# A change to a kernel

A Trainium2 kernel in raw Bass. Each change is traced through the code before it is run; then its result is given, and at the end why.

## The inputs

The reference program's inputs, by name, type and shape:

~~~text
L0_attn_x: float32 [2, 1024, 128]
L0_attn_W_qkv_v: float32 [32, 128]
L0_attn_W_qkv_u: float32 [384, 32]
L0_attn_W_o_v: float32 [32, 128]
L0_attn_W_o_u: float32 [128, 32]
L0_ffn_gate_w: float32 [128, 32]
L0_ffn_shared_gate_w: float32 [128, 256]
L0_ffn_shared_up_w: float32 [128, 256]
L0_ffn_shared_down_w: float32 [256, 128]
L0_ffn_routed_gate_w: float32 [32, 128, 256]
L0_ffn_routed_up_w: float32 [32, 128, 256]
L0_ffn_routed_down_w: float32 [32, 256, 128]
~~~

## The kernel

This version passes the check below. Parts that the changes do not touch are left out, as marked.

~~~python
from contextlib import ExitStack
import concourse.bass as bass
from concourse import mybir
F32 = mybir.dt.float32
BF16 = mybir.dt.bfloat16
I32 = mybir.dt.int32
U32 = mybir.dt.uint32
ALU = mybir.AluOpType
ACT = mybir.ActivationFunctionType
AX_X = mybir.AxisListType.X
P = 128
BANK = 512
TILES = 16
QUADS = TILES // 4
TOKENS = TILES * P
EXPERTS = 32
INNER = 256
WROW = 3 * INNER
SLOT_TILES = (TOKENS + EXPERTS * (P - 1)) // P
LAST_TILES = SLOT_TILES // 8 * 8
ROW = P + 4
NOWHERE = 4 * TOKENS
EPS = 1e-5
RSQRT_SEED = 0x5F3759DF
NEWTON_STEPS = 3
HEADS = 16
HD = 8
SEQ = 1024
GH = 4
GROUPS = 2 * HEADS // GH
UNITS = 2 * GROUPS
CHUNKS = SEQ // P
QW = 512
STEPS = CHUNKS * GH
AHEAD = 6
MBLOCKS = GH * QW // P
Q_OF_K = (3, 2, 1)
MROW = 96
SCALE = float(HD) ** -0.5
class Tally:
    def __init__(self, sem):
        self.sem, self.base, self.n = sem, 0, 0
    def done(self, ins):
        ins.then_inc(self.sem, 1)
        self.n += 1
        return self.base + self.n
ORDER = [(1, m) for m in range(AHEAD, MBLOCKS)] + [(2, m) for m in range(AHEAD)]
MAXIMA = [ORDER[2 * c:2 * c + 2] for c in range(CHUNKS)]
def ring_signals(n, j, r):
    tiles_per_ffn = len(range(r % 4, SLOT_TILES, 4))
    return 16 * n * tiles_per_ffn + 4 * (j - r % 4)
def at_least(eng, sem, value):
    if not isinstance(value, int) or value > 0:
        eng.wait_ge(sem, value)
def build(nc, x_in, w_qkv_v, w_qkv_ut, w_o_v, w_o_ut, gate_w, sh_gate, sh_up, sh_down, r_gate, r_up, r_down, out):
    x_view = x_in.rearrange("b (t p) h -> p (b t) h", p=P)
    out_view = out.rearrange("b (t p) h -> p (b t) h", p=P)
    with ExitStack() as ctx:
        def sb(name, shape, dt=F32):
            return ctx.enter_context(nc.sbuf_tensor(name, shape, dt))
        def sem(name):
            return ctx.enter_context(nc.semaphore(name))
        rows_dram = [nc.dram_tensor(f"rows{n}", (SLOT_TILES * P, ROW), F32, kind="Internal").ap() for n in range(2)]
        y_dram = [nc.dram_tensor(f"y{n}", (TOKENS, P), F32, kind="Internal").ap() for n in range(2)]
        q_dram = nc.dram_tensor("q_parts", (3, 2 * P // GH, GH * SEQ), BF16, kind="Internal").ap()
        k_dram = nc.dram_tensor("k_parts", (3, 2 * P, SEQ), BF16, kind="Internal").ap()
        pair = [ctx.enter_context(nc.psum_tensor(f"pair{i}", [P, 2 * BANK], F32)) for i in range(2)]
        bank = [pair[i // 2][:, i % 2 * BANK:(i % 2 + 1) * BANK] for i in range(4)]
        bank += [ctx.enter_context(nc.psum_tensor(f"bank{i}", [P, BANK], F32))[:, :] for i in range(4, 8)]
        w_exp = sb("w_exp", [P, EXPERTS * WROW])
        w_sh = sb("w_sh", [P, WROW])
        gate_sb = sb("gate_sb", [P, EXPERTS])
        wv_sb = sb("wv_sb", [32, P])
        wut_sb = sb("wut_sb", [32, 3 * P])
# ... lines 75 to 84 left out
        before = sb("before", [P, P], BF16)
        onesb = sb("onesb", [P, P], BF16)
        iota_i = sb("iota_i", [P, EXPERTS], I32)
        rev = sb("rev", [P, EXPERTS])
        slot_tile_i = sb("slot_tile_i", [P, 1], I32)
        slot_tile = sb("slot_tile", [P, 1])
        zeros = sb("zeros", [P, EXPERTS])
        empty_row = sb("empty_row", [P, ROW])
        stats = sb("stats", [P, TILES, 6])
# ... lines 94 to 102 left out
        score = sb("score", [P, TILES])
        count_i = sb("count_i", [P, EXPERTS], I32)
        slots_of = sb("slots_of", [P, EXPERTS])
        slots_to = sb("slots_to", [P, EXPERTS])
        base_e = sb("base_e", [P, EXPERTS])
        below = sb("below", [P, EXPERTS])
        eid = sb("eid", [P, 1])
        slot_f = sb("slot_f", [P, TILES])
        slot_i = sb("slot_i", [P, TILES], I32)
        woff = sb("woff", [1, P], I32)
        xe = [sb(f"xe{i}", [P, ROW]) for i in range(4)]
        xeT = [sb(f"xeT{i}", [P, P]) for i in range(2)]
# ... lines 115 to 125 left out
        flat2 = arena2[:, :, :, :, :].rearrange("p a c h d -> p (a c h d)")
        hit = flat2[:, 0:512].rearrange("p (t e) -> p t e", e=EXPERTS)
        cand = flat2[:, 512:1024].rearrange("p (t e) -> p t e", e=EXPERTS)
        place = flat2[:, 1024:1536].rearrange("p (t e) -> p t e", e=EXPERTS)
        onehot = flat2[:, 1536:1792].bitcast(BF16)
        onehot3 = onehot.rearrange("p (t e) -> p t e", e=EXPERTS)
        v_grp = [arena2[:, i] for i in range(2)]
        v_all = sb("v_all", [P, GROUPS, CHUNKS * GH * (HD + 1)])
# ... lines 134 to 217 left out
        quad = lambda g: slice(4 * g, 4 * g + 4)
        part_stores = lambda i: 1 if i // 2 % 2 else 3
        score_bank = lambda i, final: bank[(4, 5, 0, 1)[i % 4] if final else 4 + i % 2]
        v_bank = lambda i: bank[(2, 3, 6, 7)[i]]
        values_src = lambda i: v_bank(i).rearrange("p (c g h d) -> p g c h d", c=4, g=HEADS // GH, h=GH)
# ... lines 223 to 225 left out
        def _(sp):
            for g in range(QUADS):
                sp.dma_start(xres[:, quad(g), :], x_view[:, quad(g), :]).then_inc(x_loaded[g], 16)
            for dst, src in ((gate_sb[:, :], gate_w), (w_sh[:, 0:INNER], sh_gate), (w_sh[:, INNER:2 * INNER], sh_up),
                             (w_sh[:, 2 * INNER:].rearrange("p (c h) -> p c h", c=2), sh_down.rearrange("(c p) h -> p c h", p=P)),
                             (wv_sb[:, :], w_qkv_v), (wut_sb[:, :], w_qkv_ut), (wov_sb[:, :], w_o_v), (wout_sb[:, :], w_o_ut)):
                sp.dma_start(dst, src).then_inc(small_loaded, 16)
            sp.wait_ge(consts_ready, 1)
            def prefill(n):
                sp.dma_start(rows_dram[n].rearrange("(j p) r -> p j r", p=P),
                             empty_row[:, :].unsqueeze(1).broadcast_to([P, SLOT_TILES, ROW])).then_inc(prefilled[n], 16)
            prefill(0)
            w3 = w_exp[:, :].rearrange("p (e w) -> p e w", w=WROW)
            step = EXPERTS // 4
            for e in range(0, EXPERTS, step):
                sp.dma_start(w3[:, e:e + step, 0:INNER], r_gate[e:e + step].rearrange("e h i -> h e i")).then_inc(experts_loaded, 16)
                sp.dma_start(w3[:, e:e + step, INNER:2 * INNER], r_up[e:e + step].rearrange("e h i -> h e i")).then_inc(experts_loaded, 16)
# ... lines 243 to 245 left out
            def ffn(n):
                sp.wait_ge(scattered, 16 * TILES * (n + 1))
                def load(j, r):
                    at_least(sp, xeT_ps, n * SLOT_TILES + j - 3)
                    at_least(sp, ids_done, n * SLOT_TILES + j - 3)
                    sp.dma_start(xe[r][:, :], rows_dram[n][bass.ds(j * P, P), :]).then_inc(xe_loaded[r], 16)
                for r in range(4):
                    load(r, r)
                with sp.Fori(1, SLOT_TILES // 4) as k:
                    for r in range(4):
                        load(4 * k + r, r)
                for j in range(SLOT_TILES // 4 * 4, SLOT_TILES):
                    load(j, j % 4)
                for i in range(4):
# ... lines 260 to 263 left out
            def attention():
                def store_parts(i):
                    b, half = i // 4, i % 2
                    sp.wait_ge(part2_sb, i + 1)
                    if i // 2 % 2:
                        sp.dma_start(k_dram[:, b * P:(b + 1) * P, half * QW:(half + 1) * QW].rearrange("c p t -> p c t"),
                                     part_sb[i % 4]).then_inc(parts_stored[i % 4], 16)
                    else:
                        for c in range(3):
                            dst = q_dram[c, b * P // GH:(b + 1) * P // GH, half * GH * QW:(half + 1) * GH * QW]
                            sp.dma_start(dst.rearrange("r (h t) -> r h t", t=QW), part_sb[i % 4][:, c, :])\
                                .then_inc(parts_stored[i % 4], 16)
                def load_stacks(g, r):
                    row = 0
                    for part, n in enumerate(Q_OF_K):
                        rows = slice(row, row + n * HD)
                        row += n * HD
                        q = q_dram[0:n, bass.ds(g * HD, HD), :]
                        k = k_dram[part, bass.ds(g * GH * HD, GH * HD), :].rearrange("(d h) t -> d (h t)", h=GH)
                        sp.dma_start(q_stack[r][rows, :, :, :].rearrange("p a h t -> p (a h t)"), q).then_inc(stack_loaded[r], 16)
                        sp.dma_start(k_stack[r][rows, :, :].rearrange("p h t -> p (h t)"),
                                     k.unsqueeze(0).broadcast_to([n, HD, GH * SEQ])).then_inc(stack_loaded[r], 16)
                def load_m(u):
                    half, r = u[1] % 2, u[1] // 2 % 2
                    sp.wait_ge(mT_ready, u[0] + 1)
                    for c in range(3):
                        dst = q_stack[r][MROW + c:MROW + c + 1, half, :, :].rearrange("o h t -> o (h t)")
                        src = mT[c * MBLOCKS:(c + 1) * MBLOCKS, :]
                        sp.dma_start(dst, src).then_inc(m_loaded[half], 16)
                for i in range(4):
                    store_parts(i)
                sp.wait_ge(stacks_cleared, 1)
                for i in range(4):
                    sp.wait_ge(parts_stored[i], 16 * part_stores(i))
                load_stacks(0, 0)
                load_stacks(1, 1)
                for i in range(4, 8):
                    store_parts(i)
                for i in range(4):
                    sp.wait_ge(parts_stored[i], 32 * part_stores(i))
                load_m((0, 0))
                with sp.Fori(0, GROUPS // 2 - 1) as k:
                    for s in range(4):
                        load_m((4 * k + s + 1, s + 1))
                        if s % 2:
                            sp.wait_ge(pv_done, CHUNKS * (4 * k + s + 1))
                            load_stacks(2 * k + s // 2 + 2, s // 2)
                for s in range(3):
                    load_m((UNITS - 4 + s + 1, s + 1))
# ... lines 313 to 321 left out
        def _(pool):
# ... lines 323 to 331 left out
            nc.gpsimd.iota(slot_tile_i[:, :], pattern=[[0, 1]], base=0, channel_multiplier=1)
            w = own.done(nc.gpsimd.iota(iota_i[:, :], pattern=[[-1, EXPERTS]], base=EXPERTS, channel_multiplier=0))
            pool.wait_ge(pool_own, w)
            nc.gpsimd.affine_select(out=identf[:, :], in_=identf[:, :], compare_op=ALU.not_equal, fill=1.0,
# ... lines 336 to 350 left out
            def ffn(n):
                pool.wait_ge(prefilled[n], 16)
                for t in range(TILES):
                    if t % 4 == 0:
                        pool.wait_ge(slots_ready, n * QUADS + t // 4 + 1)
                    nc.gpsimd.indirect_dma_start(
                        rows_dram[n], bass.IndirectOffsetOnAxis(slot_i[:, t:t + 1].bitcast(U32), 0),
                        xn[:, t, :], None).then_inc(scattered, 16)
                def store(j, r):
                    pool.wait_ge(y_done, n * SLOT_TILES + j + 1)
                    pool.sem_inc(stores_begun, 1)
                    nc.gpsimd.indirect_dma_start(
                        y_dram[n], bass.IndirectOffsetOnAxis(slot_token[:, r:r + 1].bitcast(U32), 0),
                        yb[r % 4][:, :], None, bounds_check=TOKENS - 1, oob_is_err=False).then_inc(y_stored[r % 4], 16)
                with pool.Fori(0, SLOT_TILES // 8) as k:
                    for r in range(8):
                        store(8 * k + r, r)
                for j in range(LAST_TILES, SLOT_TILES):
                    store(j, j % 8)
            def attention():
                pool.wait_ge(xn_ready, QUADS + 1)
                nc.gpsimd.memset(mpart[:, :, :], 0.0)
                for i in range(2):
                    last = nc.gpsimd.memset(arena2[:, i], 0.0)
                pool.wait_ge(pool_own, own.done(last))
                def values(g, r):
                    src = v_all[:, bass.ds(g, 1), :].rearrange("p o (c h d) -> p (o c) h d", c=CHUNKS, h=GH)
                    nc.gpsimd.tensor_copy(v_grp[r][:, :, :, 0:HD + 1], src).then_inc(vgrp_ready, 1)
                def m_parts(u, half):
                    pool.wait_ge(smax_read, MBLOCKS * (u + 1))
                    at_least(pool, mT_ps, u)
                    m = rowmax[half][:, :]
                    zero = zeros[:, 0:MBLOCKS]
                    pool.wait_ge(pool_own, own.done(nc.gpsimd.tensor_tensor(mpart[:, 0, :], zero, m, ALU.subtract)))
                    pool.wait_ge(pool_own, own.done(nc.gpsimd.tensor_tensor(mrest[:, :], m, mpart[:, 0, :], ALU.add)))
                    pool.wait_ge(pool_own, own.done(nc.gpsimd.tensor_tensor(mpart[:, 1, :], zero, mrest[:, :], ALU.subtract)))
                    pool.wait_ge(pool_own, own.done(nc.gpsimd.tensor_tensor(mrest[:, :], mrest[:, :], mpart[:, 1, :], ALU.add)))
                    nc.gpsimd.tensor_tensor(mpart[:, 2, :], zero, mrest[:, :], ALU.subtract).then_inc(mparts_ready, 1)
                def rest(i):
                    pool.wait_ge(part0_sb, i + 1)
                    nc.gpsimd.tensor_tensor(rest_sb[i % 2], rest_sb[i % 2], part_sb[i % 4][:, 0, :],
                                            ALU.subtract).then_inc(rest_pool_ready, 1)
                def part2(i):
                    pool.wait_ge(part1_sb, i + 1)
                    nc.gpsimd.tensor_tensor(part_sb[i % 4][:, 2, :], rest_sb[i % 2], part_sb[i % 4][:, 1, :],
                                            ALU.subtract).then_inc(part2_sb, 1)
                for i in range(4):
                    part2(i)
                pool.wait_ge(v_sb, 2)
                values(0, 0)
                values(1, 1)
                for i in (4, 6):
                    rest(i)
                    rest(i + 1)
                    part2(i)
                    part2(i + 1)
                m_parts(0, 0)
                pool.wait_ge(v_act_sb, 2)
                per = 16
                start = own.n
                with pool.Fori(0, GROUPS // 2 - 1) as k:
                    own.base, own.n = start + k * per, 0
                    for s in range(4):
                        m_parts(4 * k + s + 1, (s + 1) % 2)
                        if s % 2:
                            pool.wait_ge(pv_done, 8 * (4 * k + s + 1))
                            values(2 * k + s // 2 + 2, s // 2)
                    assert own.n == per
                own.base, own.n = 0, start + per * (GROUPS // 2 - 1)
                for s in range(3):
                    m_parts(UNITS - 4 + s + 1, (s + 1) % 2)
# ... lines 422 to 425 left out
        def _(act):
            def xnT_out(use, g, b):
                act.wait_ge(xnT_ps, use * QUADS + g + 1)
                nc.scalar.activation(xnT[:, g * BANK:(g + 1) * BANK], b, ACT.Copy).then_inc(xnT_ready, 1)
            def transposed(use, first=0, last=QUADS):
                act.wait_ge(rstd_ready, (1, 2 + first // 2, 4)[use])
                for g in range(first, last + 1):
                    if g < last:
                        t = 4 * g + 3
                        nc.scalar.activation(xn_tile(t), xres[:, t, :], ACT.Identity, scale=rstd[:, t:t + 1],
                                             bias=shift[:, t:t + 1]).then_inc(xn_act_ready, 1)
                    if g > first:
                        xnT_out(use, g - 1, bank[(g - 1) % 2])
            def ffn(n):
# ... lines 440 to 442 left out
                for i in range(2 * QUADS):
                    act.wait_ge(shg_ps, 8 * n + i + 1)
                    at_least(act, shh_sb, 8 * n + i - 1)
                    nc.scalar.activation(silu_sb[i % 2], bank[5 * (i % 2)][:, :], ACT.Silu).then_inc(shsilu_sb, 1)
                base = n * SLOT_TILES
                def x_out(j, r):
                    act.wait_ge(xeT_ps, base + j + 1)
                    at_least(act, gu_ps, base + j - 1)
                    nc.scalar.activation(xeT[r % 2][:, :], bank[5 + r % 2][:, 0:P], ACT.Copy).then_inc(xeT_sb, 1)
                def silu(j, r):
                    act.wait_ge(gu_ps, base + j + 1)
                    at_least(act, h_done, base + j - 1)
                    nc.scalar.activation(silu_sb[r % 2][:, 0:INNER], bank[r % 2][:, 0:INNER], ACT.Silu).then_inc(silu_done, 1)
                def y_out(j, r):
                    act.wait_ge(y_ps, base + j + 1)
                    at_least(act, y_stored[r % 4], ring_signals(n, j, r))
                    nc.scalar.activation(yb[r % 4][:, :], bank[(4, 7)[r % 2]][:, 0:P], ACT.Copy).then_inc(y_done, 1)
                act.wait_ge(shh_sb, 8 * (n + 1))
                x_out(0, 0)
                def turn(j, r):
                    if not isinstance(j, int) or j + 1 < SLOT_TILES:
                        x_out(j + 1, r + 1)
                    silu(j, r)
                    if not isinstance(j, int) or j >= 3:
                        y_out(j - 3, r + 5)
                for j in range(8):
                    turn(j, j)
                with act.Fori(1, SLOT_TILES // 8) as k:
                    for r in range(8):
                        turn(8 * k + r, r)
                for j in range(LAST_TILES, SLOT_TILES):
                    turn(j, j)
                for j in range(SLOT_TILES - 3, SLOT_TILES):
                    y_out(j, j)
            def attention():
# ... lines 478 to 484 left out
                def part0(i):
                    act.wait_ge(qk_ps, i + 1)
                    if i >= 4:
                        act.wait_ge(parts_stored[i % 4], 16 * part_stores(i))
                        act.wait_ge(part2_sb, i - 1)
                        nc.scalar.activation(rest_sb[i % 2], bank[4 + i % 4][:, :], ACT.Copy)
                    nc.scalar.activation(part_sb[i % 4][:, 0, :], bank[4 + i % 4][:, :], ACT.Copy).then_inc(part0_sb, 1)
                def part1(i):
                    if i < 4:
                        act.wait_ge(rest_ready, i + 1)
                    else:
                        act.wait_ge(rest_pool_ready, i - 3)
                    nc.scalar.activation(part_sb[i % 4][:, 1, :], rest_sb[i % 2], ACT.Copy).then_inc(part1_sb, 1)
# ... lines 498 to 515 left out
                def m_out(u):
                    act.wait_ge(mT_ps, u + 1)
                    if not (isinstance(u, int) and u == 0):
                        act.wait_ge(score_ps, STEPS * (u - 1) + 1)
                    nc.scalar.activation(mT[:, :], bank[7][0:3 * MBLOCKS, 0:P // 2].bitcast(BF16), ACT.Copy).then_inc(mT_ready, 1)
                def yT_out(g):
                    act.wait_ge(yT_ps, g + 1)
                    nc.scalar.activation(xnT[:, g * BANK:(g + 1) * BANK], bank[3], ACT.Copy).then_inc(yT_ready, 1)
                def unit(u, s, turns_left=9):
                    for c in range(CHUNKS):
                        for h in range(GH):
# ... lines 527 to 529 left out
                            nc.scalar.activation(prob[i % 8], score_bank(i, turns_left == 1)[:, :], ACT.Exp, scale=SCALE).then_inc(prob_ready, 1)
                            if i == 3 and not (isinstance(u, int) and u == 0):
                                sums_out(u - 1)
                            if i == 26 and turns_left > 1:
                                m_out(u + 1)
                            if turns_left == 2 and i == 28:
                                yT_out(0)
                            if turns_left == 1 and i in (0, 16):
                                yT_out({0: 1, 16: 2}[i])
                            if turns_left == 1 and i in (24, 28):
                                xnT_out(2, {24: 0, 28: 1}[i], bank[3])
                def sums_out(u):
                    act.wait_ge(pv_done, CHUNKS * (u + 1))
                    at_least(act, o_ps, u)
                    nc.scalar.activation(oT[:, :], bank[6], ACT.Copy).then_inc(oT_ready, 1)
# ... lines 545 to 562 left out
        def _(dve):
            own = Tally(dve_own)
            def after(ins):
                dve.wait_ge(dve_own, own.done(ins))
            def add_projection(g):
                rows = xres[:, quad(g), :]
                dve.wait_ge(proj_ps, g + 1)
                return nc.vector.tensor_tensor(rows, rows, bank[7].rearrange("p (t h) -> p t h", h=P), ALU.add)\
                    .then_inc(proj_added, 1)
            def statistics(first, last):
                for t in range(4 * first, 4 * last):
                    ins = nc.vector.bn_stats(stats[:, t, :], xres[:, t, :])
                after(ins)
                for t in range(4 * first, 4 * last):
                    ins = nc.vector.bn_aggr(mv[:, t, :], stats[:, t, :])
                after(ins)
            def inverse_std(first, last):
                tiles = slice(4 * first, 4 * last)
                v, r, h = var[:, tiles], rstd[:, tiles], newton[:, tiles]
                after(nc.vector.tensor_scalar(v, mv[:, tiles, 1], EPS, None, ALU.add))
                after(nc.vector.tensor_scalar(seed[:, tiles], v.bitcast(I32), 1, None, ALU.logical_shift_right))
                after(nc.vector.tensor_scalar(r.bitcast(I32), seed[:, tiles], -1.0, float(RSQRT_SEED), ALU.mult, ALU.add))
                for _ in range(NEWTON_STEPS):
                    after(nc.vector.scalar_tensor_tensor(out=h, in0=r, scalar=-0.5, in1=r, op0=ALU.mult, op1=ALU.mult))
                    after(nc.vector.tensor_tensor(h, h, v, ALU.mult))
                    after(nc.vector.scalar_tensor_tensor(out=r, in0=h, scalar=1.5, in1=r, op0=ALU.add, op1=ALU.mult))
            def rows(g, n):
                for t in range(4 * g, 4 * g + n):
                    ins = nc.vector.tensor_scalar(xn_tile(t), xres[:, t, :], mv[:, t, 0:1], rstd[:, t:t + 1],
                                                  ALU.subtract, ALU.mult)
                ins.then_inc(xn_ready, 1)
            def normalize(use, first=0, last=QUADS):
# ... lines 595 to 599 left out
                elif use:
# ... lines 601 to 607 left out
                    if use == 3:
                        return
                    after(ins)
                    statistics(first, last)
                else:
                    for g in range(QUADS):
                        dve.wait_ge(x_loaded[g], 16)
                        statistics(g, g + 1)
                inverse_std(first, last)
                tiles = slice(4 * first, 4 * last)
                nc.vector.scalar_tensor_tensor(out=shift[:, tiles], in0=mv[:, tiles, 0], scalar=-1.0, in1=rstd[:, tiles],
                                               op0=ALU.mult, op1=ALU.mult).then_inc(rstd_ready, 1)
                for g in range(first, last):
                    rows(g, 3)
            def ffn(n):
                dve.wait_ge(consts_ready, 2)
                normalize(2 * n)
                logits = bank[2].rearrange("p (t e) -> p t e", e=EXPERTS)
                wide = lambda a: a.unsqueeze(2).broadcast_to([P, TILES, EXPERTS])
                rev3 = rev[:, :].unsqueeze(1).broadcast_to([P, TILES, EXPERTS])
                dve.wait_ge(logits_ready, n + 1)
                ins = nc.vector.tensor_reduce(top[:, :], logits, AX_X, ALU.max)
                ins.then_inc(top_ready, 1)
                dve.wait_ge(top_ready, n + 1)
                after(nc.vector.tensor_tensor(hit, logits, wide(top[:, :]), ALU.is_equal))
                after(nc.vector.tensor_tensor(cand, hit, rev3, ALU.mult))
                after(nc.vector.tensor_reduce(rtop[:, :], cand, AX_X, ALU.max))
                nc.vector.tensor_tensor(onehot3, rev3, wide(rtop[:, :]), ALU.is_equal).then_inc(onehot_ready, 1)
                def sh_product(i):
                    dve.wait_ge(shsilu_sb, 8 * n + i + 1)
                    at_least(dve, shy_ps, 4 * n + i // 2 - 1)
                    nc.vector.tensor_tensor(h_sh[i // 2 % 2][i % 2], bank[1 + 5 * (i % 2)][:, :], silu_sb[i % 2],
                                            ALU.mult).then_inc(shh_sb, 1)
                def sh_add(q):
                    dve.wait_ge(shy_ps, 4 * n + q + 1)
                    nc.vector.scalar_tensor_tensor(out=xres[:, quad(q), :], in0=bank[7].rearrange("p (t h) -> p t h", h=P),
                                                   scalar=0.5, in1=xres[:, quad(q), :], op0=ALU.mult, op1=ALU.add)\
                        .then_inc(shy_added, 1)
                dve.wait_ge(escore_ready, n + 1)
                after(nc.vector.tensor_scalar(escore[:, :], escore[:, :], 1.0, None, ALU.add))
                after(nc.vector.reciprocal(score[:, :], escore[:, :]))
                sh_product(0)
                after(nc.vector.tensor_tensor(xn[:, :, 0:P], xn[:, :, 0:P], score[:, :].unsqueeze(2).broadcast_to([P, TILES, P]), ALU.mult))
                dve.wait_ge(ranks_ready, n + 1)
                count = bank[4][:, 0:EXPERTS]
                after(nc.vector.tensor_scalar(count_i[:, :], count, float(P - 1), None, ALU.add))
                after(nc.vector.tensor_scalar(count_i[:, :], count_i[:, :], 7, 7, ALU.logical_shift_right, ALU.logical_shift_left))
                after(nc.vector.tensor_copy(slots_of[:, :], count_i[:, :]))
                after(nc.vector.tensor_tensor_scan(slots_to[:, :], slots_of[:, :], zeros[:, :], 0.0, ALU.add, ALU.add))
                after(nc.vector.tensor_tensor(base_e[:, :], slots_to[:, :], slots_of[:, :], ALU.subtract))
                ranks = bank[3].rearrange("p (t e) -> p t e", e=EXPERTS)
                for g in range(QUADS):
                    q = quad(g)
                    after(nc.vector.tensor_tensor(place[:, q], ranks[:, q], base_e[:, :].unsqueeze(1).broadcast_to([P, 4, EXPERTS]),
                                                  ALU.add))
                    after(nc.vector.tensor_tensor(place[:, q], place[:, q], onehot3[:, q], ALU.mult))
                    after(nc.vector.tensor_reduce(slot_f[:, q], place[:, q], AX_X, ALU.add))
                    nc.vector.tensor_copy(slot_i[:, q], slot_f[:, q]).then_inc(slots_ready, 1)
                after(nc.vector.tensor_scalar(below[:, :], slots_to[:, :], 1.0 / P, None, ALU.mult))
                after(nc.vector.tensor_scalar(below[:, :], below[:, :], slot_tile[:, 0:1], None, ALU.is_le))
                after(nc.vector.tensor_reduce(eid[:, :], below[:, :], AX_X, ALU.add))
                nc.vector.tensor_scalar(eid[:, :], eid[:, :], float(EXPERTS - 1), float(WROW), ALU.min, ALU.mult).then_inc(eid_ready, 1)
                sh_product(1)
                dve.wait_ge(eid_row, n + 1)
                nc.vector.tensor_copy(woff[:, :], bank[4][0:1, P:2 * P]).then_inc(woff_ready, 1)
                sh_product(2)
                sh_product(3)
                sh_add(0)
                sh_product(4)
                sh_product(5)
                sh_add(1)
                sh_product(6)
                sh_product(7)
                sh_add(2)
                sh_add(3)
                base = n * SLOT_TILES
                def hT_out(j, r):
                    dve.wait_ge(hT_ps, base + j + 1)
                    at_least(dve, y_ps, base + j - 1)
                    nc.vector.tensor_copy(hT_sb[r % 2], bank[2 + r % 2][:, 0:INNER]).then_inc(hT_done, 1)
                def product(j, r):
                    dve.wait_ge(silu_done, base + j + 1)
                    at_least(dve, hT_ps, base + j - 1)
                    nc.vector.tensor_tensor(h_sb[r % 2], bank[r % 2][:, INNER:2 * INNER], silu_sb[r % 2][:, 0:INNER],
                                            ALU.mult).then_inc(h_done, 1)
                def ids(j, r):
                    dve.wait_ge(xe_loaded[r % 4], ring_signals(n, j, r) + 16)
                    at_least(dve, y_stored[r % 4], ring_signals(n, j, r) - 16)
                    nc.vector.tensor_copy(slot_token[:, r % 8:r % 8 + 1], xe[r % 4][:, P:P + 1].bitcast(I32)).then_inc(ids_done, 1)
                def turn(j, r):
                    product(j, r)
                    if not isinstance(j, int) or j >= 2:
                        hT_out(j - 2, r)
                    if not isinstance(j, int) or j + 1 < SLOT_TILES:
                        ids(j + 1, r + 1)
                ids(0, 0)
                for j in range(8):
                    turn(j, j)
                with dve.Fori(1, SLOT_TILES // 8) as k:
                    for r in range(8):
                        turn(8 * k + r, r)
                for j in range(LAST_TILES, SLOT_TILES):
                    turn(j, j)
                for j in range(SLOT_TILES - 2, SLOT_TILES):
                    hT_out(j, j)
            def attention():
                normalize(1, 0, 2)
                for i in range(4):
                    dve.wait_ge(part0_sb, i + 1)
                    at_least(dve, part2_sb, i - 1)
                    nc.vector.tensor_tensor(rest_sb[i % 2], bank[4 + i % 4][:, :], part_sb[i % 4][:, 0, :],
                                            ALU.subtract).then_inc(rest_ready, 1)
                dve.wait_ge(stacks_cleared, 1)
                for i in range(2):
                    dve.wait_ge(v_ps, i + 1)
                    src = values_src(i)
                    for g in range(HEADS // GH):
                        ins = nc.vector.tensor_copy(values_dst(i, g), src[:, g])
                    ins.then_inc(v_sb, 1)
                normalize(1, 2, 4)
                def row_max(u, m):
                    i = MBLOCKS * u[0] + m
                    dve.wait_ge(smax_ps, i + 1)
                    at_least(dve, mparts_ready, u[0] - 1)
                    nc.vector.tensor_reduce(rowmax[u[1] % 2][:, m:m + 1], pair[m % 2][:, :], AX_X, ALU.max).then_inc(smax_read, 1)
                def store_norm(u, b, g, half):
                    dve.wait_ge(o_ps, u + 1)
                    o = bank[7].rearrange("p (t h d) -> p t h d", t=4, h=GH)
                    after(nc.vector.reciprocal(rden[:, :, :], o[:, :, :, HD]))
                    t0 = 8 * b + 4 * half
                    for t in range(4):
                        dst = xn[:, bass.ds(t0 + t, 1), bass.ds(g * GH * HD, GH * HD)].rearrange("p o (h d) -> p (o h) d", d=HD)
                        ins = nc.vector.tensor_tensor(dst, o[:, t, :, 0:HD],
                                                      rden[:, t, :].unsqueeze(2).broadcast_to([P, GH, HD]), ALU.mult)
                    ins.then_inc(o_normed, 1)
                def unit(u, s, b, g, first=False, last=9):
                    for c, blocks in enumerate(MAXIMA):
                        for ahead, m in blocks:
                            if ahead < last:
                                row_max((u + ahead, s + ahead), m)
                        if c == 2 and not first and last > 1:
                            store_norm(u - 1, b, g, (s + 1) % 2)
                def residual(g):
                    add_projection(g)
                    dve.wait_ge(proj_added, g + 1)
                    statistics(g, g + 1)
                for m in range(MBLOCKS):
                    row_max((0, 0), m)
                for m in range(AHEAD):
                    row_max((1, 1), m)
                unit(0, 0, 0, 0, first=True)
                for s in range(1, 4):
                    unit(s, s, 0, (s - 1) // 2)
# ... lines 761 to 788 left out
        def _(pe):
            pe.wait_ge(consts_ready, 2)
            def transpose_rows(use, g, b):
                pe.wait_ge(xn_ready, use * QUADS + g + 1)
                if use < 2:
                    pe.wait_ge(xn_act_ready, use * QUADS + g + 1)
                elif g == QUADS - 1:
                    pe.wait_ge(xn_act_ready, 2 * QUADS + 1)
                for t in range(4):
                    ins = nc.tensor.transpose(b[:, t * P:(t + 1) * P], xn_tile(4 * g + t), identf[:, :])
                ins.then_inc(xnT_ps, 1)
            def logits(n, g):
                if n == 0 and g == 0:
                    pe.wait_ge(small_loaded, 16 * 8)
                pe.wait_ge(xnT_ready, 2 * n * QUADS + g + 1)
                for t in range(4 * g, 4 * g + 4):
                    ins = nc.tensor.matmul(bank[2][:, t * EXPERTS:(t + 1) * EXPERTS], xnT[:, t * P:(t + 1) * P], gate_sb[:, :],
                                           start=True, stop=True)
                if g == QUADS - 1:
                    ins.then_inc(logits_ready, 1)
            def ffn(n):
                if n == 0:
                    for g in range(QUADS):
                        at_least(pe, xnT_ready, g - 1)
                        transpose_rows(0, g, bank[g % 2])
                        if g:
                            logits(0, g - 1)
                else:
                    transpose_rows(2, QUADS - 1, bank[1])
                logits(n, QUADS - 1)
                def sh_up(i):
                    q, c = i // 2, i % 2
                    at_least(pe, shh_sb, 8 * n + i - 1)
                    for part, b in ((0, bank[5 * c]), (INNER, bank[1 + 5 * c])):
                        ins = nc.tensor.matmul(b[:, :], w_sh[:, part + c * P:part + (c + 1) * P], xnT[:, q * BANK:(q + 1) * BANK],
                                               start=True, stop=True)
                    ins.then_inc(shg_ps, 1)
                def sh_down(q):
                    pe.wait_ge(shh_sb, 8 * n + 2 * q + 2)
                    at_least(pe, shy_added, 4 * n + q)
                    for t in range(4):
                        for c in range(2):
                            ins = nc.tensor.matmul(bank[7][:, t * P:(t + 1) * P], h_sh[q % 2][c][:, t * P:(t + 1) * P],
                                                   w_sh[:, 2 * INNER + c * P:2 * INNER + (c + 1) * P], start=(c == 0), stop=(c == 1))
                    ins.then_inc(shy_ps, 1)
                sh_up(0)
                pe.wait_ge(onehot_ready, n + 1)
                for t in range(TILES):
                    nc.tensor.matmul(bank[4][:, 0:EXPERTS], onesb[:, :], onehot[:, t * EXPERTS:(t + 1) * EXPERTS],
                                     start=(t == 0), stop=(t == TILES - 1))
                nc.tensor.matmul(bank[3], before[:, :], onehot, start=True, stop=False)
                for d in range(1, TILES):
                    ins = nc.tensor.matmul(bank[3][:, d * EXPERTS:], onesb[:, :], onehot[:, 0:(TILES - d) * EXPERTS],
                                           start=False, stop=(d == TILES - 1))
                ins.then_inc(ranks_ready, 1)
                sh_up(1)
                sh_up(2)
                pe.wait_ge(eid_ready, n + 1)
                nc.tensor.matmul(bank[4][0:1, P:2 * P], eid[:, :], identf[:, :], start=True, stop=True).then_inc(eid_row, 1)
                sh_up(3)
                sh_down(0)
                sh_up(4)
                sh_up(5)
                sh_down(1)
                sh_up(6)
                sh_up(7)
                sh_down(2)
                sh_down(3)
                base = n * SLOT_TILES
                def x_transpose(j, r):
                    pe.wait_ge(xe_loaded[r % 4], ring_signals(n, j, r) + 16)
                    at_least(pe, xeT_sb, base + j - 1)
                    nc.tensor.transpose(bank[5 + r % 2][:, 0:P], xe[r % 4][:, 0:P], identf[:, :]).then_inc(xeT_ps, 1)
                def weights_of(j):
                    return pe.value_load(woff[0:1, bass.ds(j, 1)], min_val=0, max_val=(EXPERTS - 1) * WROW)
                def gate_up(j, r, e):
                    pe.wait_ge(xeT_sb, base + j + 1)
                    at_least(pe, h_done, base + j - 1)
                    nc.tensor.matmul(bank[r % 2][:, :], xeT[r % 2][:, :], w_exp[:, bass.ds(e, 2 * INNER)],
                                     start=True, stop=True).then_inc(gu_ps, 1)
                def h_transpose(j, r):
                    pe.wait_ge(h_done, base + j + 1)
                    at_least(pe, hT_done, base + j - 1)
                    for c in range(2):
                        ins = nc.tensor.transpose(bank[2 + r % 2][:, c * P:(c + 1) * P], h_sb[r % 2][:, c * P:(c + 1) * P], identf[:, :])
                    ins.then_inc(hT_ps, 1)
                def down(j, r, e):
                    pe.wait_ge(hT_done, base + j + 1)
                    at_least(pe, y_done, base + j - 1)
                    for c in range(2):
                        ins = nc.tensor.matmul(bank[(4, 7)[r % 2]][:, 0:P], hT_sb[r % 2][:, c * P:(c + 1) * P],
                                               w_exp[:, bass.ds(e + 2 * INNER + c * P, P)], start=(c == 0), stop=(c == 1))
                    ins.then_inc(y_ps, 1)
                pe.wait_ge(woff_ready, n + 1)
                pe.wait_ge(experts_loaded, 16 * 16)
                pe.wait_ge(shy_added, 4 * (n + 1))
                def turns(j0, tiles=8, first=False, last=False):
                    e = {r: weights_of(j0 + r) for r in ((0,) if first else (-3, -2, -1, 0))}
                    for r in range(tiles):
                        if not (last and r == tiles - 1):
                            x_transpose(j0 + r + 1, r + 1)
                        gate_up(j0 + r, r, e[r])
                        if r < tiles - 1:
                            e[r + 1] = weights_of(j0 + r + 1)
                        if not first or r >= 2:
                            h_transpose(j0 + r - 2, r)
                        if not first or r >= 3:
                            down(j0 + r - 3, r + 1, e[r - 3])
                    if last:
                        r = tiles
                        h_transpose(j0 + r - 2, r)
                        down(j0 + r - 3, r + 1, e[r - 3])
                        h_transpose(j0 + r - 1, r + 1)
                        down(j0 + r - 2, r, e[r - 2])
                        down(j0 + r - 1, r + 1, e[r - 1])
                x_transpose(0, 0)
                turns(0, first=True)
                with pe.Fori(1, SLOT_TILES // 8) as k:
                    turns(8 * k)
                turns(LAST_TILES, SLOT_TILES - LAST_TILES, last=True)
            def attention():
                pe.wait_ge(y_done, SLOT_TILES)
                nc.tensor.matmul(bank[7][:, 0:3 * P], wv_sb[:, :], wut_sb[:, :], start=True, stop=True)
                nc.tensor.matmul(bank[7][:, 3 * P:4 * P], wov_sb[:, :], wout_sb[:, :], start=True, stop=True).then_inc(weights_ps, 1)
                def sequence_rows(b):
                    for g in (2 * b, 2 * b + 1):
                        at_least(pe, xnT_ready, QUADS + g - 1)
                        transpose_rows(1, g, bank[g % 2])
                def project_qk(i):
                    b, qk, half = i // 4, i // 2 % 2, i % 2
                    pe.wait_ge(xnT_ready, QUADS + 2 * b + half + 1)
                    at_least(pe, rest_ready, i - 3)
                    nc.tensor.matmul(bank[4 + i % 4][:, :], w_qkv[:, qk * P:(qk + 1) * P],
                                     xnT[:, (2 * b + half) * BANK:(2 * b + half + 1) * BANK], start=True, stop=True).then_inc(qk_ps, 1)
                def project_v(i):
                    for c in range(4):
                        t = 4 * i + c
                        ins = nc.tensor.matmul(v_bank(i)[:, c * P:(c + 1) * P], xnT[:, t * P:(t + 1) * P],
                                               w_qkv[:, 2 * P:3 * P], start=True, stop=True)
                    ins.then_inc(v_ps, 1)
                sequence_rows(0)
                pe.wait_ge(weights_sb, 1)
                for i in range(4):
                    project_qk(i)
                project_v(0)
                project_v(1)
                sequence_rows(1)
                for i in range(4, 8):
                    project_qk(i)
                pe.wait_ge(v_sb, 2)
                def max_scores(u, m, part):
                    h, t, i = m // 4, m % 4, MBLOCKS * u[0] + m
                    r, half = u[1] // 2 % 2, u[1] % 2
                    if part == 0:
                        at_least(pe, smax_read, i - 1)
                    ins = nc.tensor.matmul(pair[m % 2][:, part * BANK:(part + 1) * BANK], q_stack[r][0:MROW, half, h, t * P:(t + 1) * P],
                                           k_stack[r][0:MROW, h, part * BANK:(part + 1) * BANK], start=True, stop=True)
                    if part == 1:
                        ins.then_inc(smax_ps, 1)
                def scores(u, s, i, final):
                    c, h, r, half = i // GH, i % GH, s // 2 % 2, s % 2
                    at_least(pe, prob_ready, STEPS * u + i - (3 if final and i >= 2 else 1))
                    nc.tensor.matmul(score_bank(i, final)[:, :], k_stack[r][:, h, c * P:(c + 1) * P],
                                     q_stack[r][:, half, h, :], start=True, stop=True).then_inc(score_ps, 1)
                def weigh(u, s, c):
                    pe.wait_ge(prob_ready, STEPS * u + GH * (c + 1))
                    if c == 0:
                        at_least(pe, oT_ready, u)
                    for h in range(GH):
                        ins = nc.tensor.matmul(bank[6][32 * h:32 * (h + 1), :], v_grp[s // 2 % 2][:, c, h, :], prob[(c * GH + h) % 8],
                                               start=(c == 0), stop=(c == CHUNKS - 1))
                    ins.then_inc(pv_done, 1)
                def o_transpose(u):
                    pe.wait_ge(oT_ready, u + 1)
                    at_least(pe, o_normed, u)
                    pe.wait_ge(mT_ready, UNITS if isinstance(u, int) and u + 2 > UNITS else u + 2)
                    if isinstance(u, int) and u >= UNITS - 2:
                        pe.wait_ge(proj_added, u - UNITS + 4)
                    for t in range(4):
                        ins = nc.tensor.transpose(bank[7][:, t * P:(t + 1) * P], oT[:, t * P:(t + 1) * P], identf[:, :])
                    ins.then_inc(o_ps, 1)
                def m_transpose(u):
                    pe.wait_ge(mparts_ready, u + 1)
                    at_least(pe, o_normed, u - 1)
                    nc.tensor.transpose(bank[7][:, 0:P // 2].bitcast(BF16),
                                        mpart[:, :, :].rearrange("p c m -> p (c m)"), identb[:, :]).then_inc(mT_ps, 1)
                def out_transpose(g):
                    if g >= 2:
                        pe.wait_ge(o_normed, UNITS - QUADS + g + 1)
                    pe.wait_ge(smax_read, UNITS * MBLOCKS)
                    at_least(pe, yT_ready, g)
                    if g == QUADS - 1:
                        pe.wait_ge(xnT_ready, 2 * QUADS + g)
                    for t in range(4):
                        ins = nc.tensor.transpose(bank[3][:, t * P:(t + 1) * P], xn_tile(4 * g + t), identf[:, :])
                    ins.then_inc(yT_ps, 1)
                def project_out(g):
                    pe.wait_ge(yT_ready, g + 1)
                    pe.wait_ge(mT_ready, UNITS)
                    pe.wait_ge(o_normed, UNITS - QUADS + max(g + 1, 2))
                    at_least(pe, proj_added, g)
                    for t in range(4):
                        at = (4 * g + t) * P
                        ins = nc.tensor.matmul(bank[7][:, t * P:(t + 1) * P], xnT[:, at:at + P], w_out[:, :], start=True, stop=True)
                    ins.then_inc(proj_ps, 1)
                def next_norm(g):
                    at_least(pe, yT_ready, QUADS - 1)
                    pe.wait_ge(xnT_ready, 2 * QUADS + g)
                    transpose_rows(2, g, bank[3])
                beside = {(2, 6): [(out_transpose, 0)], (2, 7): [(project_out, 0), (out_transpose, 1)],
                          (1, 0): [(project_out, 1)], (1, 3): [(out_transpose, 2)], (1, 4): [(project_out, 2)],
                          (1, 5): [(next_norm, 0)], (1, 6): [(next_norm, 1)], (1, 7): [(next_norm, 2)]}
                def unit(u, s, quarter, first=False, last=9):
                    if s % 2 == 0:
                        pe.wait_ge(vgrp_ready, 2 * quarter + s // 2 + 1)
                    pe.wait_ge(m_loaded[s % 2], 48 * (2 * quarter + s // 2 + 1))
                    def values_before(c):
                        if c:
                            weigh(u, s, c - 1)
                        elif not first:
                            weigh(u - 1, s - 1 + 4, CHUNKS - 1)
                    next_group = s % 2 == 0
                    for c, blocks in enumerate(MAXIMA):
# ... lines 1012 to 1014 left out
                        for ahead, m in blocks:
                            if ahead == 2 and next_group:
                                pe.wait_ge(stack_loaded[(s // 2 + 1) % 2], 16 * 6 * (quarter + (s + 2) // 4 + 1))
                                next_group = False
                            max_scores((u + ahead, s + ahead), m, 0)
                            max_scores((u + ahead, s + ahead), m, 1)
                        if c == 6 and last > 1:
                            m_transpose(u + 1)
                        if not blocks:
                            values_before(c)
                        scores(u, s, GH * c + 2, last == 1)
                        scores(u, s, GH * c + 3, last == 1)
                        if blocks:
                            values_before(c)
                        if c == 2 and not first:
                            o_transpose(u - 1)
                        for work, quad_done in beside.get((last, c), ()):
# ... lines 1032 to 1062 left out
_ORDER = ["x", "w_qkv_v", "w_qkv_ut", "w_o_v", "w_o_ut", "gate_w", "sh_gate", "sh_up", "sh_down", "r_gate", "r_up", "r_down"]
def kernel(L0_attn_x, L0_attn_W_qkv_v, L0_attn_W_qkv_u, L0_attn_W_o_v, L0_attn_W_o_u, L0_ffn_gate_w,
# ... lines 1065 to 1069 left out
    arrays = [L0_attn_x, L0_attn_W_qkv_v, np.asarray(L0_attn_W_qkv_u).T, L0_attn_W_o_v, np.asarray(L0_attn_W_o_u).T,
              L0_ffn_gate_w, L0_ffn_shared_gate_w, L0_ffn_shared_up_w, L0_ffn_shared_down_w, L0_ffn_routed_gate_w,
              L0_ffn_routed_up_w, L0_ffn_routed_down_w]
    nc = bacc.Bacc("TRN2", target_bir_lowering=False, num_devices=1)
    given, args = {}, []
    for name, a in zip(_ORDER, arrays):
        a = np.ascontiguousarray(a)
        given[f"in_{name}"] = a
        args.append(nc.dram_tensor(f"in_{name}", a.shape, mybir.dt.from_np(a.dtype), kind="ExternalInput").ap())
    out = nc.dram_tensor("out", given["in_x"].shape, F32, kind="ExternalOutput").ap()
    build(nc, *args, out)
    return run_bass_kernel_spmd(nc, [given], core_ids=[0]).results[0]["out"]
~~~

## The check

Each version is built for the chip and then run in the instruction-level simulator with its race detector on. The run must end, and the outputs must be finite and agree with the reference within bounds. A version can fail by a data race, a semaphore race, a deadlock, NaN or inf, wrong values, a read of memory that it has not written, or a refusal by the build. The simulator fills memory that was never written with NaN and refuses most reads of bytes that still belong to an earlier tile. The race detector takes semaphore waits and drains, with what follows from them, as order. Queue order serves between TensorE's matmuls and transposes, except in the row-tile case below; on another engine it does not order a compute instruction's write after an earlier compute instruction's read, whatever the distance. It also counts as data races, when nothing orders them, two engines on one PSUM bank and 32-partition quadrant, reads included; two matmuls from different row tiles of one tiling mode into one bank and quadrant; and two Pool instructions in which different Q7 cores both read or both write the same 16 partitions, the cores being counted from each operand's start partition. A wait on an engine's compute instruction covers its earlier compute instructions. Most reads of SBUF or PSUM bytes last written under another tensor's name are refused, padding included.

## Change 1, to the kernel above

~~~diff
--- before.py
+++ after.py
@@ -663,17 +663,16 @@
                     after(nc.vector.tensor_tensor(place[:, q], place[:, q], onehot3[:, q], ALU.mult))
                     after(nc.vector.tensor_reduce(slot_f[:, q], place[:, q], AX_X, ALU.add))
                     nc.vector.tensor_copy(slot_i[:, q], slot_f[:, q]).then_inc(slots_ready, 1)
+                    if g < 3:
+                        sh_product(g + 1)
                 after(nc.vector.tensor_scalar(below[:, :], slots_to[:, :], 1.0 / P, None, ALU.mult))
                 after(nc.vector.tensor_scalar(below[:, :], below[:, :], slot_tile[:, 0:1], None, ALU.is_le))
                 after(nc.vector.tensor_reduce(eid[:, :], below[:, :], AX_X, ALU.add))
                 nc.vector.tensor_scalar(eid[:, :], eid[:, :], float(EXPERTS - 1), float(WROW), ALU.min, ALU.mult).then_inc(eid_ready, 1)
-                sh_product(1)
+                sh_add(0)
+                sh_product(4)
                 dve.wait_ge(eid_row, n + 1)
                 nc.vector.tensor_copy(woff[:, :], bank[4][0:1, P:2 * P]).then_inc(woff_ready, 1)
-                sh_product(2)
-                sh_product(3)
-                sh_add(0)
-                sh_product(4)
                 sh_product(5)
                 sh_add(1)
                 sh_product(6)
@@ -843,10 +842,10 @@
                 ins.then_inc(ranks_ready, 1)
                 sh_up(1)
                 sh_up(2)
+                sh_up(3)
+                sh_down(0)
                 pe.wait_ge(eid_ready, n + 1)
                 nc.tensor.matmul(bank[4][0:1, P:2 * P], eid[:, :], identf[:, :], start=True, stop=True).then_inc(eid_row, 1)
-                sh_up(3)
-                sh_down(0)
                 sh_up(4)
                 sh_up(5)
                 sh_down(1)
@@ -859,8 +858,11 @@
                     pe.wait_ge(xe_loaded[r % 4], ring_signals(n, j, r) + 16)
                     at_least(pe, xeT_sb, base + j - 1)
                     nc.tensor.transpose(bank[5 + r % 2][:, 0:P], xe[r % 4][:, 0:P], identf[:, :]).then_inc(xeT_ps, 1)
-                def weights_of(j):
-                    return pe.value_load(woff[0:1, bass.ds(j, 1)], min_val=0, max_val=(EXPERTS - 1) * WROW)
+                def weights_of(j, count):
+                    _, starts = nc.values_load_multi_w_load_instructions(
+                        woff[0:1, bass.ds(j, count)], engines=(mybir.EngineType.PE,), min_val=0, max_val=(EXPERTS - 1) * WROW,
+                        skip_runtime_bounds_check_because="VectorE takes the minimum of the expert's number and the last one's")
+                    return starts
                 def gate_up(j, r, e):
                     pe.wait_ge(xeT_sb, base + j + 1)
                     at_least(pe, h_done, base + j - 1)
@@ -882,30 +884,31 @@
                 pe.wait_ge(woff_ready, n + 1)
                 pe.wait_ge(experts_loaded, 16 * 16)
                 pe.wait_ge(shy_added, 4 * (n + 1))
-                def turns(j0, tiles=8, first=False, last=False):
-                    e = {r: weights_of(j0 + r) for r in ((0,) if first else (-3, -2, -1, 0))}
-                    for r in range(tiles):
-                        if not (last and r == tiles - 1):
-                            x_transpose(j0 + r + 1, r + 1)
-                        gate_up(j0 + r, r, e[r])
-                        if r < tiles - 1:
-                            e[r + 1] = weights_of(j0 + r + 1)
-                        if not first or r >= 2:
-                            h_transpose(j0 + r - 2, r)
-                        if not first or r >= 3:
-                            down(j0 + r - 3, r + 1, e[r - 3])
-                    if last:
-                        r = tiles
-                        h_transpose(j0 + r - 2, r)
-                        down(j0 + r - 3, r + 1, e[r - 3])
-                        h_transpose(j0 + r - 1, r + 1)
-                        down(j0 + r - 2, r, e[r - 2])
-                        down(j0 + r - 1, r + 1, e[r - 1])
+                def turn(j, r, e_down, e_next):
+                    if e_down is not None or j == 2:
+                        h_transpose(j - 2, (r - 2) % 8)
+                    if e_down is not None:
+                        down(j - 3, (r - 3) % 8, e_down)
+                    if not isinstance(j, int) or j + 2 < SLOT_TILES:
+                        x_transpose(j + 2, (r + 2) % 8)
+                    gate_up(j + 1, (r + 1) % 8, e_next)
+                e = weights_of(0, 8)
                 x_transpose(0, 0)
-                turns(0, first=True)
+                x_transpose(1, 1)
+                gate_up(0, 0, e[0])
+                for j in range(7):
+                    turn(j, j, e[j - 3] if j >= 3 else None, e[j + 1])
                 with pe.Fori(1, SLOT_TILES // 8) as k:
-                    turns(8 * k)
-                turns(LAST_TILES, SLOT_TILES - LAST_TILES, last=True)
+                    e = weights_of(8 * k - 4, 12)
+                    for i in range(8):
+                        turn(8 * k + i - 1, i - 1, e[i], e[i + 4])
+                e = weights_of(LAST_TILES - 4, SLOT_TILES - LAST_TILES + 4)
+                for i in range(SLOT_TILES - LAST_TILES):
+                    turn(LAST_TILES + i - 1, i - 1, e[i], e[i + 4])
+                for j in range(SLOT_TILES - 4, SLOT_TILES):
+                    if j + 1 < SLOT_TILES:
+                        h_transpose(j + 1, j + 1)
+                    down(j, j, e[j - LAST_TILES + 4])
             def attention():
                 pe.wait_ge(y_done, SLOT_TILES)
                 nc.tensor.matmul(bank[7][:, 0:3 * P], wv_sb[:, :], wut_sb[:, :], start=True, stop=True)
~~~

### Trace

1. The diff, hunk by hunk.
 - VectorE `ffn`, quad loop: `sh_product(1..3)` moves in behind each `slots_ready` signal of quads 0 to 2. It touches banks 1 and 6, `silu_sb`, `h_sh`, `shh_sb`.
 - After `eid_ready`: `sh_add(0)` and `sh_product(4)` now stand before `wait_ge(eid_row, n + 1)`. `sh_add(0)` touches bank 7, `xres` quad 0, `shy_added`; `sh_product(4)` touches bank 1, `silu_sb`, `h_sh`, `shh_sb`.
 - TensorE `ffn`: `sh_up(3)` and `sh_down(0)` move before the `eid_ready` wait and the bank 4 row matmul.
 - `weights_of(j, count)` loads several registers from `woff` at once, without a runtime bounds check.
 - `turns` becomes `turn` with a shifted body, an `e` list, and new head, loop and tail.

2. VectorE and TensorE cycle. `sh_product(1)` waits for `shsilu_sb` 8n+2. ScalarE's i=1 needs `shg_ps` 8n+2 from `sh_up(1)`, issued after `ranks_ready`. `sh_product(2)` needs `sh_up(2)`, which waits for `shh_sb` 8n+1 (product 0). `sh_product(3)` needs `sh_up(3)`, which waits for 8n+2 (product 1), and ScalarE's i=3 needs the same 8n+2. None of these depends on `eid_ready`, so the quad loop runs through.

3. Can `sh_add(0)` or `sh_product(4)` block before `eid_row`? `sh_add(0)` waits for `shy_ps` 4n+1, from `sh_down(0)`, which needs `shh_sb` 8n+2 and `shy_added` 4n. Both are met, and TensorE reaches it before waiting on `eid_ready`. `sh_product(4)` needs `sh_up(4)`, which follows the row matmul; that needs `eid_ready`, signalled before `sh_add(0)`. `sh_up(4)` also waits for `shh_sb` 8n+3 (product 2). The row matmul and `sh_up(4)` wait on nothing later in VectorE's stream. No cycle.

4. Moved accesses and the order `eid_ready` used to give.
 - `sh_up(3)` overwrites banks 5 and 6 after `shh_sb` 8n+2. Product 1 has then read bank 6, and it waited for ScalarE's read of bank 5.
 - `sh_down(0)` writes bank 7 after `shh_sb` 8n+2, a VectorE signal later than all earlier VectorE reads of that bank; for n=1 the projection adds are among them. `project_out` had already waited for `mT_ready` UNITS, ScalarE's last printed read of bank 7.
 - `sh_product(4)` rewrites `h_sh[0][0]` after its own wait `4 * n + i // 2 - 1` = 4n+1 on `shy_ps`, so `sh_down(0)` has read it. Products 2 and 3 use `h_sh[1]`; their wait is 4n, covering the previous ffn.
 - `silu_sb` parity: ScalarE's write i waits for `shh_sb` 8n+i-1, hence product i-2.

5. Bank 4: `count` is read at the head of the VectorE chain. The row matmul into `bank[4][0:1, P:2 * P]` still comes after `eid_ready`, and `woff` is copied after `eid_row`. The next writer, `down(0)`, comes after `woff_ready`. Bank 3 gets no write while `ranks` is read; its next writer is `h_transpose(1)`, also after `woff_ready`. The new products touch banks 1 and 6 only.

6. VectorE same-engine hazards: does a moved instruction break a chain of `after`? The Tally counts only its own instructions; `sh_product` and `sh_add` increment other semaphores. `place`, `slot_f` and `slot_i` slices differ by quad. `sh_add(0)` writes `xres` quad 0 long after `bn_stats` and `rows` read it, with completed waits between. ScalarE's reads of `xres` for normalization reach VectorE through `xn_act_ready`, the transposes and `logits_ready`. Does `h_sh` share bytes with `place` or `onehot`? Its allocation is in lines left out (partly left out: attention, ffn, kernel, normalize, unit). `flat2` spans 2·8·4·32 = 2048 columns if `arena2` matches the `v_grp` use, and the routing views take 1792. Four 512-column blocks cannot fit in the remaining 256; printed lines show no aliasing.

7. New tile schedule. SLOT_TILES = 6112 // 128 = 47, LAST_TILES = 40. With X, G, H, D for the four steps, the old order is X0, X1 G0, X2 G1, X3 G2 H0, X4 G3 H1 D0, X5 G4 H2 D1. The new head gives X0 X1 G0; turn 0: X2 G1; turn 1: X3 G2; turn 2: H0 X4 G3; turn 3: H1 D0 X5 G4. The sequence is identical.
 Turn 6 gives H4 D3 X8 G7. Loop k=1, i=0 is turn 7: H5 D4 X9 G8. k=4 ends at turn 38: G39.

8. Tail: i=0..6 runs turns 39..45. Turn 39 is H37 D36 X41 G40; turn 44 issues X46; turn 45 is H43 D42, no X47, G46. The final loop gives H44 D43, H45 D44, H46 D45, D46. The old tail was G46 H44 D43, H45 D44, H46 D45 D46. Same again, so cross-engine waits and ring counts meet the same increments.

9. Slot indices. At turn 8k-1, r=-1: H uses (−3)%8 = 5 for tile 8k-3, D uses 4 for 8k-4, X uses 1 for 8k+1, G uses 0 for 8k. For X, `ring_signals(n, 8k+1, 1)` = 16·n·12 + 4·8k, plus 16, as in the old code. In the final loop r=j, and parity picks banks (4, 7), (2, 3) correctly.

10. Weight indices. Head: `e` covers 0..7; turn 6 uses e[3] and e[7]. Loop: 8k-4..8k+7; i=7 is turn 8k+6, with e[7] = 8k+3 for D and e[11] = 8k+7 for G. Tail: 36..46, 11 values; turn 45 uses e[6]=42 and e[10]=46; final D43..D46 use e[7..10]. All match.

11. Range and data: the largest read, 36+11 = 47, is inside `woff[1, 128]`. VectorE fills all of it before `woff_ready`, and the first load stands after that wait. The values are at most 31·768 = 23808; the furthest `w_exp` access ends at 24576 = EXPERTS·WROW. Dropping the runtime check alters no value, since `ALU.min` clamps. For n=1, `woff` is rewritten after `eid_row`, a TensorE signal behind all loads of n=0.

12. Builder question: do up to 12 values loaded together fit the registers, and is a 12-element load accepted? The old loop also named 11 values per body, though over shorter spans. The Trainium skill does not say how many registers a sequencer holds or how wide such a load may be. This remains open and is no evidence of a refusal.

13. Weighing: the riskiest new access is the early `sh_down(0)` into bank 7 with VectorE's `sh_add(0)` before `eid_row`. It is closed by `pe.wait_ge(shh_sb, 8 * n + 2 * q + 2)` and by the row matmul needing only `eid_ready`. The tile sequence is unchanged instruction for instruction. The residue is the multi-load's limits and the unseen allocation of `h_sh`. The forecast is a pass.

Verdict before the run: it passes the check (chance of passing: 85 in 100).

### Result

The version passed the check.

## Why change 1 passed

A near version deadlocked:

~~~text
DeadlockException: Deadlock detected!
simulate(): machine quiescent with 5 timeline(s) still parked — deadlock:
  Core 0: DVE waits for PE, PE waits for DVE.
  The program has branches, so an instruction said to be still to come may never run.
  Core 0: DVE is stuck at I-3611 (EventSemaphore, just before kernel.py:686): hT_ps (Sem144) is 46 and must be >= 47. PE I-8872 (Matmult, kernel.py:875) would add 1, but comes 1699 instructions after I-6117, where PE is stuck; 21 more instructions would add to it.
[cut]
~~~

From that version to this one:

~~~diff
--- before.py
+++ after.py
@@ -906,9 +906,8 @@
                 for i in range(SLOT_TILES - LAST_TILES):
                     turn(LAST_TILES + i - 1, i - 1, e[i], e[i + 4])
-                for j in range(SLOT_TILES - 3, SLOT_TILES + 1):
+                for j in range(SLOT_TILES - 4, SLOT_TILES):
                     if j + 1 < SLOT_TILES:
                         h_transpose(j + 1, j + 1)
-                    if j < SLOT_TILES:
-                        down(j, j, e[j - LAST_TILES + 4])
+                    down(j, j, e[j - LAST_TILES + 4])
             def attention():
                 pe.wait_ge(y_done, SLOT_TILES)
~~~

The easiest place to break was the tail of TensorE's rebuilt tile loop. The seven `turn` calls there run turns 39 to 45, and the last transposes h for tile 43 and does `down` for tile 42. H44 to H46 and D43 to D46 remain. `for j in range(SLOT_TILES - 4, SLOT_TILES):` walks j = 43 to 46 and issues H44 D43, H45 D44, H46 D45, D46, the same order as the old tail.

The near version began at `SLOT_TILES - 3`, so j ran from 44 to 47: H45 D44, H46 D45, D46, then an empty trip. H44 and D43 never ran. `hT_ps` therefore stopped at 46, while VectorE's `hT_out(46)` waits for base + 47; the message shows exactly that, in the first ffn. TensorE is likely parked in `down(46)`, waiting for `hT_done` 47. The increments listed as still to come fit the second ffn's code: 5 + 8 + 7 + 2 = 22, which is the named one plus 21 more.

The rule comes from the code: both engines count tiles on one semaphore, so each tile needs exactly one increment. The skill pages' account of hangs, an unsatisfiable semaphore wait, agrees. A chip run is not run.

The trace in hindsight. The forecast was right. Step 8 decided it: it listed the tail tile by tile, including H44 and D43, the two that the near version dropped. Steps 7, 9 and 10 recount correctly. Step 12's doubt about the 12-value load is settled for this build and simulator; the limit itself stays unstated. Step 6 could not see where `h_sh` is allocated, and part of `normalize` is left out; the pass shows that the checker found no conflict there. The moved `sh_down(0)`, named as riskiest in step 13, holds by its waits, but the near version's run tests the loop's tail instead.

To carry over. When a software-pipelined loop is re-phased, list every stage's tile numbers at the head, at the loop joints and in the drain, and check that each stage signals once per tile, up to the count its consumer waits for.
